# A change to a kernel

A Trainium2 kernel in raw Bass for eight cores. Each change is traced through the code before it is run; then its result is given, and at the end why.

## The inputs

From the reference program:

~~~python
kernel_name = 'mk_conv_seq_d2_conv_nchw64_r2_8c1685'
~~~

The reference program's inputs, by name, type and shape, before any split over the cores:

~~~text
x: float32 [32, 32, 32, 32]
L0_conv_pe_g: float32 [32]
L0_conv_pe_b: float32 [32]
L0_conv_norm1_g: float32 [2, 32]
L0_conv_norm1_b: float32 [2, 32]
L0_conv_qkv_w: float32 [2, 32, 96]
L0_conv_qkv_b: float32 [2, 96]
L0_conv_proj_w: float32 [2, 32, 32]
L0_conv_proj_b: float32 [2, 32]
L0_conv_rpb: float32 [2, 225, 8]
L0_conv_norm2_g: float32 [2, 32]
L0_conv_norm2_b: float32 [2, 32]
L0_conv_fc1_w: float32 [2, 32, 64]
L0_conv_fc1_b: float32 [2, 64]
L0_conv_fc2_w: float32 [2, 64, 32]
L0_conv_fc2_b: float32 [2, 32]
L1_conv_Wg: float32 [16, 32]
L1_conv_bg: float32 [16]
L1_conv_Wz: float32 [32, 16]
L1_conv_bz: float32 [32]
~~~

## The kernel

This version passes the check below. Parts that the changes do not touch are left out, as marked.

~~~python
from contextlib import ExitStack
import numpy as np
import concourse.bass as bass
from concourse import mybir
F32 = mybir.dt.float32
F32R = mybir.dt.float32r
ACT = mybir.ActivationFunctionType
ALU = mybir.AluOpType
AX_X = mybir.AxisListType.X
P = 128
CORES = 8
C, SIDE = 32, 32
QUAD = P // C
IMGS = QUAD
TOK = SIDE * SIDE
WS, SHIFT, NH = 8, 4, 8
HD = C // NH
WTOK = WS * WS
SCALE = HD ** -0.5
HID = 2 * C
CI = C // 2
EPS = 1e-5
HALF = 512
HALVES = TOK // HALF
UNITS0 = (SIDE // WS) * (SIDE // (2 * WS))
GCOL = 32
EXP_AND_LN, GELU = 6, 10
def shape_constants():
    p = np.arange(P)
    f = np.float32
# ... lines 31 to 44 stand in the diff
    cols["head8"] = ((p[:, None] % C) // HD == np.arange(NH)[None]).astype(f)
    x = p % 32
# ... lines 47 to 54 left out
    for r in range(P):
        j, half, t, h = r // 64, r // 32 % 2, r % 32 // NH, r % NH
# ... lines 57 to 88 left out
    at, spans = 0, {}
# ... lines 90 to 100 left out
    cols = {"pe_g": images(w["pe_g"]), "pe_b": images(w["pe_b"])}
    for b in range(2):
        for name, key, at in (("n1g", "norm1_g", 0), ("n1b", "norm1_b", 0), ("n2g", "norm2_g", 0), ("n2b", "norm2_b", 0),
                              ("qb", "qkv_b", 0), ("kb", "qkv_b", C), ("vb", "qkv_b", 2 * C), ("pb", "proj_b", 0),
                              ("f2b", "fc2_b", 0), ("f1b0_", "fc1_b", 0), ("f1b1_", "fc1_b", C)):
# ... lines 106 to 120 left out
    table = w["rpb"].transpose(0, 2, 1)
# ... lines 122 to 125 left out
def build(nc, x, consts, spans, weights, places, biases, out):
    ctx = ExitStack()
    with ctx:
        def sb(name, shape, dt=F32, where=ctx):
            return where.enter_context(nc.sbuf_tensor(name, shape, dt))
        def sem(name):
            return ctx.enter_context(nc.semaphore(name))
        ps = ctx.enter_context(nc.psum_tensor("ps", [P, 8, HALF], F32))
        xa = sb("xa", [P, TOK])
        xb = sb("xb", [P, TOK])
        cst = sb("cst", [P, consts.shape[1]])
        def const(name):
            return cst[:, spans[name][0]:spans[name][1]]
        ident, centre = const("ident"), const("centre")
# ... lines 140 to 142 left out
        def v(name):
            return wts[:, places[name][0]:places[name][1]]
        byq = sb("byq", [P, 2, NH * WTOK])
# ... lines 146 to 159 stand in the diff
        wg1 = sb("wg1", [P, GCOL])
        wghi = sb("wghi", [P, GCOL], F32R)
# ... lines 162 to 175 left out
        nd2 = sb("nd2", [P, 2, 2 * P])
        rcp = sb("rcp", [P, 2, P])
# ... lines 178 to 185 stand in the diff
        qx = sb("qx", [P, 2, 2, NH, WTOK])
# ... lines 187 to 191 left out
        hn = sb("hn", [P, TOK])
# ... lines 193 to 204 left out
        s_const = sem("s_const")
        s_x = [sem(f"s_x{h}") for h in range(HALVES)]
        s_wts, s_rest, s_bm, s_biask = (
            sem("s_wts"), sem("s_rest"), sem("s_bm"), [sem(f"s_biask{b}") for b in range(2)])
        p_set, p_mask, s_onehot, s_ind, s_gw, s_bq0, s_bk0 = [sem(n) for n in (
# ... lines 210 to 219 stand in the diff
        (n_hi, n_lo, n_mx, n_red, n_m8, n_mt, n_cr, n_g, n_gv, n_s, n_exp, n_pv, n_y, n_z, n_nd, n_rcp, n_tmp,
         n_res, n_zero) = [sem("n_" + n) for n in (
             "hi lo mx red m8 mt cr g gv s exp pv y z nd rcp tmp res zero".split())]
        n_ops = [sem(f"n_ops{i}") for i in range(QUAD)]
        n_c = [sem(f"n_c{u}") for u in range(HALVES * IMGS)]
        n_first = [sem(f"n_first{n}") for n in range(2)]
        n_xq = [sem(f"n_xq{u}") for u in range(HALVES * IMGS)]
        n_out = [sem(f"n_out{n}") for n in range(2)]
        def after(eng, signal, count):
            if count > 0:
                eng.wait_ge(signal, count)
# ... lines 231 to 329 stand in the diff
                return [(0, WS, WS * it)]
            if it < SIDE // WS - 1:
                return [(0, WS, WS * it + SHIFT)]
            return [(0, SHIFT, SIDE - SHIFT), (SHIFT, SHIFT, 0)]
# ... lines 334 to 346 stand in the diff
                return None
            it, k = divmod(u % UNITS0, 2)
# ... lines 349 to 355 left out
        def att_tensor(pe, u0, n, mlp, ahead, src):
            blk = u0 // n
            end = u0 + n
            def values(u, b, keyed):
                pe.wait_ge(a_hs, u + 1)
                pe.wait_ge(a_k32, keyed)
                after(pe, a_vx, u)
                nc.tensor.matmul(ps[:, 0, P:2 * P], hs[:, u % 3, :], wv[:, blk].rearrange("p i c -> p (i c)"),
                                 start=True, stop=True).then_inc(a_v, 1)
# ... lines 365 to 371 stand in the diff
                                 start=True, stop=True).then_inc(a_qk, 1)
            def max_scores(u, b, at):
# ... lines 374 to 421 left out
            def project(u, b, valued):
                pe.wait_ge(a_ots, u + 1)
                pe.wait_ge(a_vx, valued)
                if not last_of_block(u):
                    after(pe, a_res, u)
                for w in range(2):
                    for i in range(IMGS):
# ... lines 429 to 469 stand in the diff
                    max_scores(u + 1, 1 - b, 2)
                if u > u0:
                    denominators(u - 1, 1 - b)
# ... lines 473 to 489 stand in the diff
            end = u0 + n
            def queries(u, b):
# ... lines 492 to 494 left out
                nc.scalar.activation(q32[:, b], pq, ACT.Identity, bias=fold(blk, 0)).then_inc(a_q32, 1)
# ... lines 496 to 501 left out
            def max_queries(u, b):
                act.wait_ge(a_q32, u + 1)
                after(act, a_mx, 4 * u - 4)
                for a in range(2):
                    for j in range(2):
                        r = slice(64 * a + C * j, 64 * a + C * j + C)
                        op = nc.scalar.activation(pairs(qm, b, a)[r, :, j], q32[r, b], ACT.Copy)
                op.then_inc(a_qm, 1)
# ... lines 510 to 513 left out
            def values(u, b):
                act.wait_ge(a_v, u + 1)
                after(act, a_pv, u - 1)
                for w in range(2):
                    r = slice(64 * w, 64 * w + 64)
                    for e in range(2):
                        at = 8 * e + HD * w
                        op = nc.scalar.activation(
                            vx[r, b].rearrange("p i (g e) c -> p i g e c", e=2)[:, :, :, e, at:at + HD],
                            pvv[r, :, :, e], ACT.Copy)
                op.then_inc(a_vx, 1)
            def sums_copy(u, b):
                act.wait_ge(a_pv, u + 1)
                after(act, a_ots, u - 1)
                nc.scalar.activation(nd[:, b].rearrange("p i n -> p (i n)"), po, ACT.Copy).then_inc(a_nd, 1)
            def invert_sums(u, b):
                act.wait_ge(a_den, u + 1)
                after(act, a_rden, u)
                nc.scalar.activation(lden[:], pdn, ACT.Ln).then_inc(a_ld, 1)
                act.wait_ge(a_ld, u + 1)
                after(act, a_ots, u - 1)
                nc.scalar.activation(rden[:, b].rearrange("p i n -> p (i n)"), lden[:], ACT.Exp, scale=-1.0)\
# ... lines 536 to 554 stand in the diff
                    queries(u + 2, b)
                    keys(u + 2, b)
                if u > u0:
                    invert_sums(u - 1, 1 - b)
                if u + 1 < end:
# ... lines 560 to 573 stand in the diff
            end = u0 + n
            def spread(u, b):
                dve.wait_ge(a_q32, u + 1)
                after(dve, a_s, 4 * u - 4)
                nc.vector.tensor_tensor(
                    qx[:, b], q32[:, b].unsqueeze(2).broadcast_to([P, 2, NH, WTOK]),
                    head8.unsqueeze(1).unsqueeze(3).broadcast_to([P, 2, NH, WTOK]), ALU.mult).then_inc(a_qx, 1)
# ... lines 581 to 593 left out
            def max_spread(u, b):
# ... lines 595 to 598 left out
                nc.vector.tensor_tensor(mxx[:, b].rearrange("p h (s n) -> p (h s) n", s=2),
                                        mrow[:, b].unsqueeze(1).broadcast_to([P, 2 * NH, 32]),
                                        const("hsel").unsqueeze(2).broadcast_to([P, 2 * NH, 32]),
                                        ALU.mult).then_inc(a_mxx, 1)
            def residual(u):
                it, b = divmod(u - u0, 2)
                dve.wait_ge(a_pr, u + 1)
                for w in range(2):
                    window = ppr(u)[:, w, :].rearrange("p (r s) -> p r s", s=WS)
                    for r, count, y in strip(blk, it):
                        at = rows[:, y:y + count, 16 * b + 8 * w:16 * b + 8 * w + 8]
                        op = nc.vector.scalar_tensor_tensor(at, window[:, r:r + count], fold(blk, 3), at,
                                                            ALU.add, ALU.add)
# ... lines 612 to 646 stand in the diff
            blk = u0 // n
            def stage(u, it, keyed):
                pool.wait_ge(s_norm[half_of(blk, u)], norm + 1)
# ... lines 650 to 700 left out
        def pool_settle(pool, op):
            pool_steps[0] += 1
# ... lines 703 to 709 stand in the diff
            return mm
        def fold_tensor(blk):
            nc.tensor.matmul(pfold(blk)[:, 16:16 + C], const("sel")[0:C, :], v(f"rp{blk}")[0:C, :], start=True, stop=True)
            for c in range(3):
                fold_product(blk, c, v(f"rq{blk}")[0:C, c * C:(c + 1) * C], v(f"n1b{blk}")[0:C])
            for f in range(2):
# ... lines 716 to 725 stand in the diff
            for c, name in ((1, "kb"), (2, "vb"), (4, "f1b0_"), (5, "f1b1_")):
# ... lines 727 to 748 stand in the diff
                for e in range(2):
# ... lines 750 to 753 left out
        def attention_onehots(dve):
# ... lines 755 to 757 left out
            for a in range(2):
                other = slice(64 - 64 * a, 128 - 64 * a)
# ... lines 760 to 763 left out
        def bias_masked(kind):
            to, plain = bmq[:, kind], byq[:, 1].rearrange("p (h m) -> p h m", h=NH)
# ... lines 766 to 769 left out
        def bias_high(act):
            act.wait_ge(s_byk, 64)
            nc.scalar.activation(bst[:], byk[:], ACT.Copy).then_inc(s_byhi, 1)
        def bias_low(dve):
            dve.wait_ge(s_byhi, 1)
# ... lines 775 to 786 stand in the diff
                to = kbx[other].rearrange("p b (w a) h m -> p b a w (h m)", a=2)[:, b, a, ws]
                biases_of = bmq[other, kind].rearrange("p h m -> p (h m)").unsqueeze(1)\
                    .broadcast_to([64, ws.stop - ws.start, NH * WTOK])
                sp.dma_start(to.bitcast(F32), biases_of.bitcast(F32)).then_inc(s_biask[b], 16)
# ... lines 791 to 798 left out
        def split(dve, h):
# ... lines 800 to 818 left out
        py = ps[:, 6, :]
# ... lines 820 to 837 left out
        def nl_tensor(pe):
            def max_scores(m):
                i, s = divmod(m, 2 * BLOCKS)
                if s == 0:
                    pe.wait_ge(n_ops[i], OPERANDS)
                if m in (AHEAD, BLOCKS):
                    for signal in n_first:
                        pe.wait_ge(signal, 1 + m // BLOCKS)
# ... lines 846 to 853 stand in the diff
                after(pe, n_cr, u)
# ... lines 855 to 857 left out
            def values(i):
                pe.wait_ge(n_cr, 2 * i + 1)
                for m in range(BLOCKS):
                    mm = nc.tensor.matmul(pg[:, m, :], lop[:, i, m * P:(m + 1) * P], gw[:], start=True, stop=True)
                mm.then_inc(n_g, 1)
# ... lines 863 to 878 left out
            def finish(u):
# ... lines 880 to 884 left out
                for o, w in ((pnum, v("wz")), (pden, const("den"))):
                    for q in range(QUAD):
                        mm = nc.tensor.matmul(o[C * q:C * q + C, :], w, ys[:, u % 2, q * P:(q + 1) * P],
                                              start=True, stop=True)
                mm.then_inc(n_z, 1)
            def rest():
                for step in range(STEPS):
                    e = step - LEAD
                    if AHEAD <= step < SCORES:
                        max_scores(step)
                    if AHEAD <= step < LEAD:
                        keep_clock(6, 1)
                    if 0 <= e < SCORES:
                        exp_scores(e)
                    if (q := one_of(e - SUMS_LAG - QUEUED + 1, QUEUED, 2 * PARTS)) is not None:
                        sums(q // 2, q % 2)
                    if (u := one_of(step - ROWS_AT, BLOCKS, PARTS)) is not None:
# ... lines 902 to 907 left out
        def add_tokens(engine, u):
            t = tmp[:, u % 2, :].rearrange("p (y x) -> p y x", x=SIDE)
            own = xq[:, u, :].rearrange("p (y x) -> p y x", x=SIDE)
            for x0, x1 in ((0, SIDE - SHIFT), (SIDE - SHIFT, SIDE)):
                tx = (x0 + SHIFT) % SIDE
# ... lines 913 to 928 left out
            def invert_sums(u, part):
                at = part * P // 2
                if part == 0:
                    dve.wait_ge(n_nd, u + 1)
                    after(dve, n_tmp, u - 1)
                nc.vector.reciprocal(rcp[:, u % 2, at:at + P // 2], nd2[:, u % 2, P + at:P + at + P // 2])\
                    .then_inc(n_rcp, 1)
# ... lines 936 to 1052 left out
        def _(sp):
            sp.dma_start(cst[:, 0:FIRST_CONSTS], consts[:, 0:FIRST_CONSTS]).then_inc(s_const, 16)
            sp.dma_start(wts[:], weights).then_inc(s_wts, 16)
            sp.dma_start(cst[:, FIRST_CONSTS:], consts[:, FIRST_CONSTS:]).then_inc(s_rest, 16)
            for n in range(2):
                for r in range(2):
# ... lines 1059 to 1064 stand in the diff
            bias_rows(sp, 0, slice(0, 2), PLAIN)
            bias_rows(sp, 1, slice(0, 1), PLAIN)
            bias_rows(sp, 1, slice(1, 2), RIGHT)
            sp.wait_ge(a_mx, 4 * (TOTAL - 3))
            bias_rows(sp, 0, slice(0, 2), BELOW)
            sp.wait_ge(a_mx, 4 * (TOTAL - 2))
# ... lines 1071 to 1073 left out
            for n in range(2):
                sp.wait_ge(n_out[n], 16 * QUAD * PARTS // 2)
        @block.gpsimd
        def _(pool):
# ... lines 1078 to 1086 stand in the diff
                pool.wait_ge(a_kb, 2 * min(u + 3, UNITS0))
# ... lines 1088 to 1093 stand in the diff
            pool.wait_ge(s_gw, 1)
            def rows_beside(u):
                tile, i = ((lop, 1.0), (rop, 0.0))[u % 2], u // 2
                if i < IMGS:
                    pool.wait_ge(a_kb, 2 * min(UNITS0 + u + 3, 2 * UNITS0))
                    pool.wait_ge(a_hs, min(UNITS0 + u + 4, 2 * UNITS0))
                    pool.wait_ge(a_ots, UNITS0 + max(u - 1, 0))
                    nc.gpsimd.memset(tile[0][3 * C:P, i].bitcast(F32), tile[1]).then_inc(n_zero, 1)
                    pool.wait_ge(n_zero, u + 1)
            att_pool(pool, UNITS0, UNITS0, xa, 3, rows_beside)
            nl_pool(pool)
# ... lines 1105 to 1172 stand in the diff
            max_scores_ahead, rest = nl_tensor(pe)
            for m in range(AHEAD - 1):
                max_scores_ahead(m)
            contract(pe, 1, 1)
            max_scores_ahead(AHEAD - 1)
            keep_clock(7, 10)
            rest()
        @block.scalar
        def _(act):
            x_q = x.rearrange("i c h w -> (i c) (h w)")
            for h in range(HALVES):
                act.dma_start(half_cols(xa, h), x_q[:, h * HALF:(h + 1) * HALF]).then_inc(s_x[h], 16)
            for r in range(2):
# ... lines 1186 to 1230 stand in the diff
            table(EXP_AND_LN)
            for h in range(HALVES):
                act.wait_ge(s_mres[h], 2)
            nl_scalar(act)
        @block.vector
        def _(dve):
# ... lines 1237 to 1264 stand in the diff
            mlp_residual(dve, 1, 1)
# ... lines 1266 to 1280 left out
    columns, places, biases = lay_out(named)
# ... lines 1282 to 1288 left out
~~~

## The check

Each version is built for the chip and then run in the instruction-level simulator with its race detector on. The run must end, and the outputs must be finite and agree with the reference within bounds. A version can fail by a data race, a semaphore race, a deadlock, NaN or inf, wrong values, a read of memory that it has not written, or a refusal by the build. The simulator fills memory that was never written with NaN and refuses most reads of bytes that still belong to an earlier tile.

## Change 1, to the kernel above

~~~diff
--- before.py
+++ after.py
@@ -31,14 +31,7 @@
     cols = {}
     same = (p[:, None] // C == p[None, :] // C).astype(f)
     cols["centre"] = np.eye(P, dtype=f) - same / f(C)
-    varsel = np.zeros((P, C), f)
-    varsel[p, p // C] = f(1) / f(C)
-    cols["varsel"] = varsel
-    spread = np.zeros((P, QUAD, QUAD, C), f)
-    for t in range(QUAD):
-        for i in range(QUAD):
-            spread[C * t + i, t, i] = 1
-    cols["spread"] = spread.reshape(P, QUAD * P)
+    cols["share"] = np.full((P, C), f(1) / f(C))
     cols["eps"] = np.full((P, 1), EPS, f)
     cols["onehot"] = np.tile(np.eye(WTOK, dtype=f), (2, 2))
     cols["img4"] = (p[:, None] // C == np.arange(QUAD)[None]).astype(f)
@@ -146,14 +139,13 @@
         byk = sb("byk", [P, 2, NH * WTOK])
         bmq = sb("bmq", [P, 4, NH, WTOK], F32R)
         bst = sb("bst", [P, 2, NH * WTOK], F32R)
-        sc1 = sb("sc1", [P, 2, 3 * C])
-        sc2 = sb("sc2", [P, 2, HID])
+        byr = sb("byr", [P, NH * WTOK], F32R)
+        gained = sb("gained", [P, 2, 3 * C + HID])
+        level = sb("level", [P, 2, 3 * C + HID])
         wq = sb("wq", [P, 2, QUAD, C])
         wk = sb("wk", [P, 2, QUAD, C])
         wv = sb("wv", [P, 2, QUAD, C])
         wp = sb("wp", [P, 2, 2, C])
-        w1 = sb("w1", [P, 2, 2, QUAD, C])
-        w2 = sb("w2", [P, 2, 2, QUAD, C])
         folds = sb("folds", [P, 2, 6])
         def fold(blk, c):
             return folds[:, blk, c:c + 1]
@@ -178,8 +170,8 @@
         tmp = sb("tmp", [P, 2, P])
         res = sb("res", [P, 2, P // SIDE, SIDE])
         sq = sb("sq", [P, HALVES, HALF])
-        sd = sb("sd", [P, HALVES, P])
-        rs = sb("rs", [P, HALVES, P])
+        lnv = sb("lnv", [P, HALVES, HALF])
+        rs = sb("rs", [P, HALVES, HALF])
         ge = sb("ge", [P, 2, 2, HALF])
         qm = sb("qm", [P, 2, 4, 2, WTOK], F32R)
         kbx = sb("kbx", [P, 2, 4, NH, WTOK], F32R)
@@ -210,10 +202,10 @@
             "p_set", "p_mask", "s_onehot", "s_ind", "s_gw", "s_bq0", "s_bk0")]
         s_byk, s_byhi, s_bst = sem("s_byk"), sem("s_byhi"), sem("s_bst")
         s_foldmm, s_fold, s_set = sem("s_foldmm"), sem("s_fold"), sem("s_set")
-        s_wset = sem("s_wset")
-        (s_cen, s_kept, s_sq, s_var, s_sd, s_rstd, s_bc, s_norm, s_aff, s_f1, s_gelu, s_f2, s_mres) = [
+        s_wset, s_gain, s_lvl, s_level, s_byr = [sem(n) for n in "s_wset s_gain s_lvl s_level s_byr".split()]
+        (s_cen, s_al, s_sq, s_var, s_ln, s_rstd, s_norm, s_aff, s_f1, s_gelu, s_f2, s_mres) = [
             [sem(f"s_{n}{h}") for h in range(HALVES)]
-            for n in "cen kept sq var sd rstd bc norm aff f1 gelu f2 mres".split()]
+            for n in "cen al sq var ln rstd norm aff f1 gelu f2 mres".split()]
         (a_hs, a_qk, a_v, a_q32, a_k32, a_qm, a_kb, a_qx, a_vx, a_mx, a_red, a_mt, a_mxx, a_s, a_exp,
          a_pv, a_nd, a_den, a_ld, a_rden, a_ots, a_pr, a_res, a_kbd) = [sem("a_" + n) for n in (
              "hs qk v q32 k32 qm kb qx vx mx red mt mxx s exp pv nd den ld rden ots pr res kbd".split())]
@@ -231,99 +223,114 @@
         def units(n, body):
             for i in range(n):
                 body(i // 2, i % 2, lambda off: 0 <= i + off < n)
-        varsel = const("varsel")
-        spread = const("spread").rearrange("p (t n) -> p t n", t=QUAD)
+        share = const("share")
         def half_cols(t, h):
             return t[:, h * HALF:(h + 1) * HALF]
         def turned(h):
             first = h * HALF + SHIFT * SIDE
             count = min(HALF, TOK - first)
             return [(first, count, 0)] + [(0, HALF - count, count)] * (count < HALF)
-        def token_half(n, h):
-            return turned(h) if n == 4 else [(h * HALF, HALF, 0)]
-        def norm_banks(n, h):
-            if h == 0 and n in (2, 4):
-                return 2, 2, 2
-            if (n, h) == (3, 0):
-                return 1, 7, 4
-            if (n, h) == (3, 1):
-                return 6, 6, 6
-            return 2 * h, 2 * h + 1, 4 + h
-        def pcen(n, h):
-            return ps[:, norm_banks(n, h)[0], :]
-        def pvar(n, h):
-            return ps[:, norm_banks(n, h)[1], 0:P]
-        def pbc(n, h):
-            return ps[:, norm_banks(n, h)[2], :]
+        centres = ps[:, 4:8, 0:P]
+        spreads = ps[:, 4:8, P:2 * P]
+        def quarter(n, h, j):
+            return (h * HALF + j * P + (SHIFT * SIDE if n == 4 else 0)) % TOK
         def centred(pe, n, h, src):
-            for first, count, to in token_half(n, h):
-                mm = nc.tensor.matmul(pcen(n, h)[:, to:to + count], centre, src[:, first:first + count], start=True, stop=True)
+            for j in range(QUAD):
+                at = quarter(n, h, j)
+                for i in range(QUAD):
+                    r = slice(C * i, C * i + C)
+                    mm = nc.tensor.matmul(centres[C * j:C * j + C, i], centre[r, r], src[r, at:at + P], start=True, stop=True)
             mm.then_inc(s_cen[h], 1)
         def variances(pe, n, h):
             pe.wait_ge(s_sq[h], n + 1)
-            for t in range(QUAD):
-                mm = nc.tensor.matmul(pvar(n, h)[C * t:C * t + C], varsel, sq[:, h, t * P:(t + 1) * P],
-                                      start=True, stop=True)
+            for i in range(QUAD):
+                for j in range(QUAD):
+                    r = slice(C * j, C * j + C)
+                    mm = nc.tensor.matmul(spreads[C * i:C * i + C, j], share[r], sq[r, h, i * P:(i + 1) * P],
+                                          start=True, stop=True)
             mm.then_inc(s_var[h], 1)
-        def factors(pe, n, h):
-            pe.wait_ge(s_rstd[h], n + 1)
-            for t in range(QUAD):
-                mm = nc.tensor.matmul(pbc(n, h)[:, t * P:(t + 1) * P], spread[:, t], rs[:, h], start=True, stop=True)
-            mm.then_inc(s_bc[h], 1)
+        def aligned(h):
+            return ps[:, 2 + h, :]
+        def centred_aligned(pe, h):
+            nc.tensor.matmul(aligned(h), centre, half_cols(xa, h), start=True, stop=True).then_inc(s_al[h], 1)
         def keep_clock(bank, n):
             for _ in range(n):
                 nc.tensor.matmul(ps[:, bank, 0:P], centre, centre, start=True, stop=True)
         def squares(act, n, h):
             act.wait_ge(s_cen[h], n + 1)
-            nc.scalar.activation(sq[:, h], pcen(n, h), ACT.Square).then_inc(s_sq[h], 1)
+            nc.scalar.activation(sq[:, h].rearrange("p (i t) -> p i t", i=QUAD), centres, ACT.Square).then_inc(s_sq[h], 1)
         def deviations(act, n, h):
             act.wait_ge(s_var[h], n + 1)
-            nc.scalar.activation(sd[:, h], pvar(n, h), ACT.Ln, bias=const("eps")).then_inc(s_sd[h], 1)
-            act.wait_ge(s_sd[h], n + 1)
-            nc.scalar.activation(rs[:, h], sd[:, h], ACT.Exp, scale=-0.5).then_inc(s_rstd[h], 1)
-        def kept(act, n, h, dst):
-            act.wait_ge(s_cen[h], n + 1)
-            nc.scalar.activation(half_cols(dst, h), pcen(n, h), ACT.Copy).then_inc(s_kept[h], 1)
-        def normalised(dve, n, h, dst):
-            dve.wait_ge(s_bc[h], n + 1)
-            dve.wait_ge(s_kept[h], n + 1)
-            nc.vector.tensor_tensor(half_cols(dst, h), half_cols(dst, h), pbc(n, h), ALU.mult).then_inc(s_norm[h], 1)
+            nc.scalar.activation(lnv[:, h].rearrange("p (j t) -> p j t", j=QUAD), spreads, ACT.Ln,
+                                 bias=const("eps")).then_inc(s_ln[h], 1)
+            act.wait_ge(s_ln[h], n + 1)
+            after(act, s_norm[h], n)
+            nc.scalar.activation(rs[:, h], lnv[:, h], ACT.Exp, scale=-0.5).then_inc(s_rstd[h], 1)
+        def normalised(dve, n, h, src, dst):
+            dve.wait_ge(s_rstd[h], n + 1)
+            at = quarter(n, h, 0)
+            count = min(HALF, TOK - at)
+            for first, to, size in ((at, 0, count), (0, count, HALF - count)):
+                if size:
+                    o = slice(h * HALF + to, h * HALF + to + size)
+                    op = nc.vector.tensor_tensor(dst[:, o], src[:, first:first + size], rs[:, h, to:to + size], ALU.mult)
+            op.then_inc(s_norm[h], 1)
         def embedded(dve, h):
+            dve.wait_ge(s_al[h], 1)
+            dve.wait_ge(s_rstd[h], 1)
+            nc.vector.scalar_tensor_tensor(half_cols(xa, h), aligned(h), v("pe_g"), rs[:, h], ALU.mult, ALU.mult)\
+                .then_inc(s_norm[h], 1)
             dve.wait_ge(s_norm[h], 1)
-            nc.vector.tensor_scalar(half_cols(xa, h), half_cols(xa, h), v("pe_g"), v("pe_b"),
-                                    ALU.mult, ALU.add).then_inc(s_aff[h], 1)
+            nc.vector.tensor_scalar(half_cols(xa, h), half_cols(xa, h), v("pe_b"), None, ALU.add).then_inc(s_aff[h], 1)
         def table(number):
             nc.scalar.add_instruction(mybir.InstLoadActFuncSet(name=nc.get_next_instruction_name(), act_func_set_id=number))
         def hidden(h, f):
-            return ps[:, 2 + f if h else 3 - f, :]
+            return ps[:, (2, 4)[h] + f, :]
+        def folded(h):
+            return ps[:, (2, 6)[h]:(4, 8)[h], 0:HALF // 2]
         def expand(pe, blk, h):
             pe.wait_ge(s_norm[h], 2 * blk + 3)
-            for f in range(2):
-                nc.tensor.matmul(hidden(h, f), w1[:, blk, f].rearrange("p a b -> p (a b)"),
-                                 half_cols(hn, h), start=True, stop=True).then_inc(s_f1[h], 1)
+            for i in range(QUAD):
+                for f in range(2):
+                    r, o = slice(C * i, C * i + C), C * ((i + f) % QUAD)
+                    at = 3 * C + C * f
+                    mm = nc.tensor.matmul(hidden(h, f)[o:o + C], level[r, blk, at:at + C], half_cols(hn, h)[r],
+                                          start=True, stop=True)
+            mm.then_inc(s_f1[h], 1)
         def gelu(act, blk, h, f):
-            act.wait_ge(s_f1[h], 2 * blk + f + 1)
+            act.wait_ge(s_f1[h], blk + 1)
             nc.scalar.activation(ge[:, h, f, :], hidden(h, f), ACT.Gelu,
                                  bias=fold(blk, 4 + f)).then_inc(s_gelu[h], 1)
         def contract(pe, blk, h):
             pe.wait_ge(s_gelu[h], 2 * blk + 2)
-            for f in range(2):
-                mm = nc.tensor.matmul(ps[:, 4 + h, :], w2[:, blk, f].rearrange("p a b -> p (a b)"), ge[:, h, f, :],
-                                      start=(f == 0), stop=(f == 1))
+            for first in range(2):
+                for i in range(QUAD):
+                    for part in range(2):
+                        f = (first + part) % 2
+                        g = C * ((i + f) % QUAD)
+                        mm = nc.tensor.matmul(folded(h)[C * i:C * i + C, part], v(f"r2{blk}")[g:g + C, C * f:C * f + C],
+                                              ge[g:g + C, h, f, part * (HALF // 2):(part + 1) * (HALF // 2)],
+                                              start=(first == 0), stop=(first == 1))
             mm.then_inc(s_f2[h], 1)
         def mlp_residual(dve, blk, h):
             dve.wait_ge(s_f2[h], blk + 1)
-            bank = ps[:, 4 + h, :]
             if blk == 1:
-                for first, count, to in turned(h):
-                    own = xb[:, first:first + count]
-                    op = nc.vector.scalar_tensor_tensor(own, bank[:, to:to + count], v("f2b1"), own, ALU.add, ALU.add)
+                for part in range(2):
+                    at = (h * HALF + part * (HALF // 2) + SHIFT * SIDE) % TOK
+                    pieces = [(at, 0, min(HALF // 2, TOK - at))]
+                    if at + HALF // 2 > TOK:
+                        pieces.append((0, TOK - at, at + HALF // 2 - TOK))
+                    for first, to, size in pieces:
+                        own = xb[:, first:first + size]
+                        op = nc.vector.scalar_tensor_tensor(own, folded(h)[:, part, to:to + size], v("f2b1"), own, ALU.add, ALU.add)
                 op.then_inc(s_mres[h], 1)
                 return
-            bank, from_rows, to_rows = [t.rearrange("p (y x) -> p y x", x=SIDE) for t in (bank, half_cols(xa, h), half_cols(xb, h))]
-            for x0, x1, tx in ((SHIFT, SIDE, 0), (0, SHIFT, SIDE - SHIFT)):
-                op = nc.vector.scalar_tensor_tensor(to_rows[:, :, tx:tx + x1 - x0], bank[:, :, x0:x1], v("f2b0"),
-                                                    from_rows[:, :, x0:x1], ALU.add, ALU.add)
+            for part in range(2):
+                o = slice(h * HALF + part * (HALF // 2), h * HALF + (part + 1) * (HALF // 2))
+                bank, from_rows, to_rows = [t.rearrange("p (y x) -> p y x", x=SIDE) for t in (folded(h)[:, part], xa[:, o], xb[:, o])]
+                for x0, x1, tx in ((SHIFT, SIDE, 0), (0, SHIFT, SIDE - SHIFT)):
+                    op = nc.vector.scalar_tensor_tensor(to_rows[:, :, tx:tx + x1 - x0], bank[:, :, x0:x1], v("f2b0"),
+                                                        from_rows[:, :, x0:x1], ALU.add, ALU.add)
             op.then_inc(s_mres[h], 1)
         def strip(blk, it):
             if blk == 0:
@@ -334,13 +341,13 @@
         pq = ps[:, 0, 0:P].rearrange("p (w n) -> p w n", w=2)
         pvv = ps[:, 0, P:2 * P].rearrange("p (i g e d) -> p i g e d", i=IMGS, e=2, d=HD)
         pk = ps[:, 0, 2 * P:3 * P].rearrange("p (w n) -> p w n", w=2)
-        EXP_BANKS = (1, 4, 5, 7)
+        EXP_BANKS = (4, 5, 6, 7)
         TILES = (0, 2, 1, 3)
         def last_of_block(u):
             return u % UNITS0 == UNITS0 - 1
-        po, pdn = ps[:, 6, 0:256], ps[:, 6, 256:512]
+        po, pdn = ps[:, 1, 0:256], ps[:, 1, 256:512]
         def ppr(u):
-            bank, at = (6, 0) if last_of_block(u) else (0, 3 * P)
+            bank, at = (1, 0) if last_of_block(u) else (0, 3 * P)
             return ps[:, bank, at:at + P].rearrange("p (w n) -> p w n", w=2)
         def masked_kind(u):
             if u < UNITS0:
@@ -365,7 +372,7 @@
             def queries_keys(u, b):
                 pe.wait_ge(a_hs, u + 1)
                 after(pe, a_k32, u)
-                after(pe, a_vx, min(u - 1, end) if u > u0 + 1 else u)
+                after(pe, a_vx, u - 1 if u > u0 + 1 else u)
                 after(pe, a_res, u - 4)
                 nc.tensor.matmul(ps[:, 0, 0:P], wq[:, blk].rearrange("p i c -> p (i c)"), hs[:, u % 3, :], start=True, stop=True)
                 nc.tensor.matmul(ps[:, 0, 2 * P:3 * P], wk[:, blk].rearrange("p i c -> p (i c)"), hs[:, u % 3, :],
@@ -429,41 +436,29 @@
                         mm = nc.tensor.matmul(ppr(u)[C * i:C * i + C, w, :], wp[:, blk, w, :], ots[:, b, i, :],
                                               start=True, stop=True)
                 mm.then_inc(a_pr, 1)
-            values(u0, 0, u0)
             queries_keys(u0, 0)
+            values(u0, 0, u0 + 1)
             ahead(0)
-            pe.wait_ge(a_vx, u0 + 1)
             queries_keys(u0 + 1, 1)
             if blk == 0:
-                keep_clock(7, 4)
-            for at in range(2):
-                if blk == 1:
-                    pe.wait_ge(s_gelu[1], at + 1)
+                keep_clock(1, 6)
+                pe.wait_ge(s_bk0, 64)
+            for at in range(4):
                 max_scores(u0, 0, at)
-            ahead(1)
-            max_scores(u0, 0, 2)
-            max_scores(u0, 0, 3)
-            if blk == 0:
-                keep_clock(7, 4)
+                if at == 1:
+                    ahead(1)
             ahead(2)
-            ahead(3)
-            if blk == 1:
-                pe.wait_ge(s_mres[1], 1)
             for u in range(u0, end):
                 b = u % 2
                 if u == end - 1:
-                    pe.wait_ge(a_red, 4 * end)
-                    pe.wait_ge(a_res, u0 + n // 2)
-                    centred(pe, mlp, 0, src)
+                    pe.wait_ge(s_ln[0], mlp + 1)
                 exp_scores(u, b)
-                if u == u0:
-                    ahead(4)
                 if u + 1 < end:
                     max_scores(u + 1, 1 - b, 0)
                     max_scores(u + 1, 1 - b, 1)
                 else:
-                    pe.wait_ge(s_kept[0], mlp + 1)
-                    variances(pe, mlp, 0)
+                    pe.wait_ge(a_red, 4 * end)
+                    expand(pe, blk, 0)
                 if u + 2 < end:
                     queries_keys(u + 2, b)
                 if u + 1 < end:
@@ -473,17 +468,22 @@
                 if u + 1 < end:
                     values(u + 1, 1 - b, min(u + 3, end))
                     max_scores(u + 1, 1 - b, 3)
+                if u == end - 2:
+                    pe.wait_ge(a_exp, 4 * u + 4)
+                    pe.wait_ge(a_res, u0 + n // 2)
+                    centred(pe, mlp, 0, src)
                 sums(u, b)
+                if u == end - 2:
+                    variances(pe, mlp, 0)
                 if u - 2 >= u0:
                     project(u - 2, b, min(u + 2, end))
             denominators(end - 1, 1)
-            factors(pe, mlp, 0)
-            expand(pe, blk, 0)
-            pe.wait_ge(a_res, end - 2)
             project(end - 2, 0, end)
-            keep_clock(5, 5)
             contract(pe, blk, 0)
-            keep_clock(5, 6)
+            if blk == 0:
+                pe.wait_ge(s_mres[0], 1)
+                centred(pe, 3, 0, xb)
+                variances(pe, 3, 0)
             project(end - 1, 1, end)
         def att_scalar(act, u0, n, mlp, ahead):
             blk = u0 // n
@@ -536,19 +536,15 @@
                     .then_inc(a_rden, 1)
             queries(u0, 0)
             keys(u0, 0)
+            max_queries(u0, 0)
             values(u0, 0)
-            max_queries(u0, 0)
             ahead(0)
             queries(u0 + 1, 1)
             keys(u0 + 1, 1)
             max_queries(u0 + 1, 1)
             ahead(1)
-            ahead(2)
             for u in range(u0, end):
                 b = u % 2
-                if u == end - 1:
-                    squares(act, mlp, 0)
-                    kept(act, mlp, 0, hn)
                 for i in range(IMGS):
                     exps(u, b, i)
                 if u + 2 < end:
@@ -560,14 +556,16 @@
                     values(u + 1, 1 - b)
                 if u + 2 < end:
                     max_queries(u + 2, b)
-                if u == end - 1:
+                if u == end - 2:
+                    squares(act, mlp, 0)
+                sums_copy(u, b)
+                if u == end - 2:
                     deviations(act, mlp, 0)
-                sums_copy(u, b)
-            invert_sums(end - 1, 1)
             table(GELU)
             for f in range(2):
                 gelu(act, blk, 0, f)
             table(EXP_AND_LN)
+            invert_sums(end - 1, 1)
         def att_vector(dve, u0, n, tokens, mlp, ahead):
             rows = tokens[:].rearrange("p (y x) -> p y x", x=SIDE)
             blk = u0 // n
@@ -612,35 +610,30 @@
                 op.then_inc(a_res, 1)
             ahead(0)
             first_keys(u0)
-            if blk == 0:
-                spread(u0, 0)
+            spread(u0, 0)
             for at in range(4):
                 maxima(u0, 0, at)
-                if at == 1:
-                    ahead(1)
+            ahead(1)
             max_spread(u0, 0)
-            if blk == 1:
-                spread(u0, 0)
             ahead(2)
             for u in range(u0, end):
                 b = u % 2
+                if u == end - 1:
+                    normalised(dve, mlp, 0, tokens, hn)
                 if u - 3 >= u0:
                     residual(u - 3)
-                if u == u0:
-                    ahead(3)
                 if u + 1 < end:
                     spread(u + 1, 1 - b)
                     for at in range(4):
                         maxima(u + 1, 1 - b, at)
                     max_spread(u + 1, 1 - b)
             residual(end - 3)
-            normalised(dve, mlp, 0, hn)
+            residual(end - 2)
+            mlp_residual(dve, blk, 0)
             dve.wait_ge(a_rden, end)
             dve.wait_ge(a_nd, end)
             dve.wait_ge(a_ots, end - 1)
             nc.vector.tensor_tensor(ots[:, 1], nd[:, 1], rden[:, 1], ALU.mult).then_inc(a_ots, 1)
-            residual(end - 2)
-            mlp_residual(dve, blk, 0)
             residual(end - 1)
         def att_pool(pool, u0, n, normed, norm, between):
             rows = normed[:].rearrange("p (y x) -> p y x", x=SIDE)
@@ -703,7 +696,7 @@
             op.then_inc(p_set, 1)
             pool.wait_ge(p_set, pool_steps[0])
         def pfold(blk):
-            return ps[:, 6 + blk, 0:64]
+            return ps[:, 0, 64 * blk:64 * blk + 64]
         def fold_product(blk, to, w, vector):
             for i in range(QUAD):
                 mm = nc.tensor.matmul(pfold(blk)[C * i:C * i + C, to:to + 1], w, vector, start=True, stop=True)
@@ -716,10 +709,10 @@
                 mm = fold_product(blk, 4 + f, v(f"r1{blk}")[0:C, f * C:(f + 1) * C], v(f"n2b{blk}")[0:C])
             mm.then_inc(s_foldmm, 1)
         def fold_values(pe, blk):
-            pe.wait_ge(s_fold, blk + 1)
+            pe.wait_ge(s_fold, 2)
             fold_product(blk, 8, v(f"rp{blk}")[0:C, :], folds[0:C, blk, 2:3]).then_inc(s_foldmm, 1)
         def fold_vector(dve, blk):
-            dve.wait_ge(s_foldmm, blk + 1)
+            dve.wait_ge(s_foldmm, 2)
             for j in range(2):
                 nc.vector.tensor_scalar(wp[:, blk, j, :], pfold(blk)[:, 16:16 + C], const("jsel")[:, j:j + 1], None, ALU.mult)
             nc.vector.tensor_scalar(fold(blk, 0), pfold(blk)[:, 0:1], v(f"qb{blk}"), SCALE, ALU.add, ALU.mult)
@@ -727,22 +720,31 @@
                 op = nc.vector.tensor_scalar(fold(blk, c), pfold(blk)[:, c:c + 1], v(f"{name}{blk}"), None, ALU.add)
             op.then_inc(s_fold, 1)
         def fold_last(dve, blk):
-            dve.wait_ge(s_foldmm, blk + 3)
+            dve.wait_ge(s_foldmm, 4)
             nc.vector.tensor_scalar(fold(blk, 3), pfold(blk)[:, 8:9], v(f"pb{blk}"), None, ALU.add).then_inc(s_fold, 1)
         def weights_pool(pool, blk):
-            nc.gpsimd.tensor_scalar(sc1[:, blk, 0:C], v(f"rq{blk}")[:, 0:C], v(f"n1g{blk}"), SCALE, ALU.mult, ALU.mult)
-            nc.gpsimd.tensor_scalar(sc1[:, blk, C:3 * C], v(f"rq{blk}")[:, C:3 * C], v(f"n1g{blk}"), 0.0, ALU.mult, ALU.add)
-            pool_settle(pool, nc.gpsimd.tensor_scalar(sc2[:, blk], v(f"r1{blk}"), v(f"n2g{blk}"), 0.0, ALU.mult, ALU.add))
             own = img4.unsqueeze(2).broadcast_to([P, QUAD, C])
-            nc.gpsimd.tensor_tensor(wq[:, blk], sc1[:, blk, 0:C].unsqueeze(1).broadcast_to([P, QUAD, C]), own, ALU.mult)
-            nc.gpsimd.tensor_tensor(wk[:, blk], sc1[:, blk, C:2 * C].unsqueeze(1).broadcast_to([P, QUAD, C]), own, ALU.mult)
-            nc.gpsimd.tensor_tensor(wv[:, blk], sc1[:, blk, 2 * C:3 * C].unsqueeze(1).broadcast_to([P, QUAD, C]), own, ALU.mult)
-            for f in range(2):
-                nc.gpsimd.tensor_tensor(w1[:, blk, f], sc2[:, blk, f * C:f * C + C].unsqueeze(1).broadcast_to([P, QUAD, C]),
-                                        own, ALU.mult)
-                op = nc.gpsimd.tensor_tensor(
-                    w2[:, blk, f], v(f"r2{blk}")[:, f * C:f * C + C].unsqueeze(1).broadcast_to([P, QUAD, C]), own, ALU.mult)
+            pool.wait_ge(s_level, blk + 1)
+            for n, w in enumerate((wq, wk, wv)):
+                op = nc.gpsimd.tensor_tensor(w[:, blk], level[:, blk, C * n:C * n + C].unsqueeze(1).broadcast_to([P, QUAD, C]),
+                                             own, ALU.mult)
             op.then_inc(s_wset, 1)
+        def gains(pool, blk):
+            g = gained[:, blk]
+            nc.gpsimd.tensor_scalar(g[:, 0:C], v(f"rq{blk}")[:, 0:C], v(f"n1g{blk}"), SCALE, ALU.mult, ALU.mult)
+            nc.gpsimd.tensor_scalar(g[:, C:3 * C], v(f"rq{blk}")[:, C:3 * C], v(f"n1g{blk}"), 0.0, ALU.mult, ALU.add)
+            nc.gpsimd.tensor_scalar(g[:, 3 * C:], v(f"r1{blk}"), v(f"n2g{blk}"), 0.0, ALU.mult, ALU.add).then_inc(s_gain, 1)
+        def plevel(blk):
+            return ps[:, 1, 256 * blk:256 * blk + 3 * C + HID]
+        def level_tensor(pe):
+            pe.wait_ge(s_gain, 2)
+            for blk in range(2):
+                mm = nc.tensor.matmul(plevel(blk), centre, gained[:, blk], start=True, stop=True)
+            mm.then_inc(s_lvl, 1)
+        def level_copies(act):
+            act.wait_ge(s_lvl, 1)
+            for blk in range(2):
+                nc.scalar.activation(level[:, blk], plevel(blk), ACT.Copy).then_inc(s_level, 1)
         def attention_zeros(pool):
             pool_settle(pool, nc.gpsimd.memset(vx[:].rearrange("p b t h e -> p (b t h e)"), 0.0))
             for j in range(2):
@@ -775,12 +777,15 @@
             nc.vector.tensor_tensor(bst[64:P], byk[64:P], bst[64:P].bitcast(F32), ALU.subtract).then_inc(s_bst, 1)
         def bias_by_query(act):
             act.wait_ge(s_bq0, 32)
+            nc.scalar.activation(byr[:], byq[:, 0], ACT.Copy).then_inc(s_byr, 1)
+        def bias_rows_plain(sp):
+            sp.wait_ge(s_byr, 1)
             for a in range(2):
                 other = slice(64 - 64 * a, 128 - 64 * a)
-                op = nc.scalar.activation(
-                    kbx[other].rearrange("p b (w a) h m -> p (b w) a (h m)", a=2)[:, :, a],
-                    byq[other, 0].unsqueeze(1).broadcast_to([64, 4, NH * WTOK]), ACT.Copy)
-            op.then_inc(s_bk0, 1)
+                for b in range(2):
+                    to = kbx[other].rearrange("p b (w a) h m -> p b a w (h m)", a=2)[:, b, a]
+                    sp.dma_start(to.bitcast(F32), byr[other].unsqueeze(1).broadcast_to([64, 2, NH * WTOK]).bitcast(F32))\
+                        .then_inc(s_bk0, 16)
         def bias_rows(sp, b, ws, kind):
             for a in range(2):
                 other = slice(64 - 64 * a, 128 - 64 * a)
@@ -846,8 +851,6 @@
                 after(pe, n_red, m - 2)
                 scores(ps[:, m % 3, :], lop[0:P - 1], rop[0:P - 1], i, *block_and_half(m)).then_inc(n_mx, 1)
             def max_scores_ahead(m):
-                if m == 2:
-                    pe.wait_ge(s_gelu[1], 4)
                 max_scores(m)
             def max_rows(u):
                 pe.wait_ge(n_m8, u + 1)
@@ -1059,6 +1062,7 @@
                     sp.dma_start(byk[64 * r:64 * r + 64, n], biases[n, 1]).then_inc(s_byk, 16)
             for r in range(2):
                 sp.dma_start(byq[64 * r:64 * r + 64, 1], biases[1, 0]).then_inc(s_bm, 16)
+            bias_rows_plain(sp)
             RIGHT, BELOW, BOTH, PLAIN = range(4)
             sp.wait_ge(p_mask, 4)
             sp.wait_ge(a_mx, 4 * UNITS0)
@@ -1078,9 +1082,10 @@
             pool_settle(pool, attention_zeros(pool))
             pool.wait_ge(s_const, CONST_LOADED)
             pool.wait_ge(s_wts, 16)
+            for blk in range(2):
+                gains(pool, blk)
             pool.wait_ge(s_rest, 16)
             weights_pool(pool, 0)
-            weights_pool(pool, 1)
             def between(u):
                 if u == 0:
                     pool.wait_ge(s_bm, 32)
@@ -1088,6 +1093,9 @@
                 if u < 4:
                     bias_masked(u).then_inc(p_mask, 1)
                     pool.wait_ge(p_mask, u + 1)
+                if u == 4:
+                    weights_pool(pool, 1)
+                    pool.wait_ge(s_wset, 2)
             att_pool(pool, 0, UNITS0, xb, 1, between)
             pool.wait_ge(a_ots, UNITS0)
             value_weights(pool)
@@ -1105,68 +1113,62 @@
         @block.tensor
         def _(pe):
             pe.wait_ge(s_const, CONST_LOADED)
-            keep_clock(5, 4)
-            for h in range(HALVES):
-                pe.wait_ge(s_x[h], 16)
-                centred(pe, 0, h, xa)
-            for h in range(HALVES):
-                variances(pe, 0, h)
-            keep_clock(5, 3)
-            for h in range(HALVES):
-                factors(pe, 0, h)
+            keep_clock(1, 6)
+            pe.wait_ge(s_x[0], 16)
+            centred(pe, 0, 0, xa)
+            centred_aligned(pe, 0)
+            variances(pe, 0, 0)
+            pe.wait_ge(s_x[1], 16)
+            pe.wait_ge(s_ln[0], 1)
+            centred(pe, 0, 1, xa)
+            centred_aligned(pe, 1)
+            variances(pe, 0, 1)
+            level_tensor(pe)
+            pe.wait_ge(s_aff[0], 1)
+            pe.wait_ge(s_ln[1], 1)
+            centred(pe, 1, 0, xa)
+            variances(pe, 1, 0)
             pe.wait_ge(s_rest, 16)
-            pe.wait_ge(s_wts, 16)
             fold_tensor(0)
-            for h in range(HALVES):
-                pe.wait_ge(s_aff[h], 1)
-                centred(pe, 1, h, xa)
             fold_tensor(1)
-            for h in range(HALVES):
-                variances(pe, 1, h)
-            keep_clock(5, 3)
+            pe.wait_ge(s_aff[1], 1)
+            pe.wait_ge(s_ln[0], 2)
+            centred(pe, 1, 1, xa)
+            variances(pe, 1, 1)
             for blk in range(2):
                 fold_values(pe, blk)
-            for h in range(HALVES):
-                factors(pe, 1, h)
+            pe.wait_ge(s_level, 2)
+            keep_clock(1, 3)
             pe.wait_ge(s_wset, 1)
             pe.wait_ge(s_fold, FOLDED)
             pe.wait_ge(s_onehot, 1)
-            pe.wait_ge(s_ind, 1)
-            pe.wait_ge(s_bk0, 1)
-            pe.wait_ge(s_bst, 1)
-            att_tensor(pe, 0, UNITS0, 2, lambda step: None, xa)
-            pe.wait_ge(s_mres[0], 1)
-            centred(pe, 3, 0, xb)
+            def first_scores(step):
+                if step == 2:
+                    pe.wait_ge(s_ind, 1)
+                    pe.wait_ge(s_bst, 1)
+                    pe.wait_ge(s_ln[1], 2)
+            att_tensor(pe, 0, UNITS0, 2, first_scores, xa)
             pe.wait_ge(a_res, UNITS0)
+            pe.wait_ge(s_ln[0], 4)
             centred(pe, 2, 1, xa)
-            variances(pe, 3, 0)
             variances(pe, 2, 1)
-            keep_clock(6, 4)
-            factors(pe, 3, 0)
-            keep_clock(6, 6)
             pe.wait_ge(s_wset, 2)
             def second_half(step):
                 if step == 0:
-                    factors(pe, 2, 1)
-                    keep_clock(7, 4)
+                    pe.wait_ge(s_ln[1], 3)
                     expand(pe, 0, 1)
                 elif step == 1:
                     contract(pe, 0, 1)
-                elif step == 2:
+                else:
                     pe.wait_ge(s_mres[1], 1)
                     centred(pe, 3, 1, xb)
-                elif step == 3:
-                    pe.wait_ge(s_kept[1], 4)
                     variances(pe, 3, 1)
-                else:
-                    factors(pe, 3, 1)
+                    pe.wait_ge(s_ln[1], 4)
             att_tensor(pe, UNITS0, UNITS0, 4, second_half, xb)
             pe.wait_ge(a_res, 2 * UNITS0)
             centred(pe, 4, 1, xb)
             variances(pe, 4, 1)
-            keep_clock(7, 5)
-            factors(pe, 4, 1)
-            keep_clock(7, 3)
+            pe.wait_ge(s_ln[1], 5)
             expand(pe, 1, 1)
             pe.wait_ge(n_zero, 2 * IMGS)
             pe.wait_ge(s_gw, 1)
@@ -1186,45 +1188,39 @@
                 act.dma_start(byq[64 * r:64 * r + 64, 0], biases[0, 0]).then_inc(s_bq0, 16)
             table(EXP_AND_LN)
             act.wait_ge(s_const, CONST_LOADED)
-            for n in range(2):
-                for h in range(HALVES):
-                    squares(act, n, h)
-                for h in range(HALVES):
-                    deviations(act, n, h)
-                for h in range(HALVES):
-                    kept(act, n, h, (xa, xb)[n])
-                if n == 0:
-                    bias_by_query(act)
+            for h in range(HALVES):
+                squares(act, 0, h)
+                deviations(act, 0, h)
+            level_copies(act)
+            bias_by_query(act)
+            squares(act, 1, 0)
+            deviations(act, 1, 0)
+            squares(act, 1, 1)
+            deviations(act, 1, 1)
             act.wait_ge(s_rest, 16)
             nc.scalar.activation(cls[:], const("cls"), ACT.Copy)
             nc.scalar.activation(off[:], const("off").rearrange("p (t n) -> p t n", t=3), ACT.Copy)
             nc.scalar.activation(ind[:], const("ind").rearrange("p (t n) -> p t n", t=4), ACT.Copy).then_inc(s_ind, 1)
             bias_high(act)
             act.wait_ge(s_fold, FOLDED)
-            act.wait_ge(s_wset, 1)
             act.wait_ge(s_onehot, 1)
             att_scalar(act, 0, UNITS0, 2, lambda step: None)
             squares(act, 3, 0)
+            deviations(act, 3, 0)
             squares(act, 2, 1)
-            deviations(act, 3, 0)
-            kept(act, 3, 0, xa)
             deviations(act, 2, 1)
-            kept(act, 2, 1, hn)
-            table(GELU)
             def second_half(step):
                 if step == 0:
+                    table(GELU)
                     for f in range(2):
                         gelu(act, 0, 1, f)
                     table(EXP_AND_LN)
-                elif step == 1:
+                else:
                     squares(act, 3, 1)
-                else:
-                    kept(act, 3, 1, xa)
                     deviations(act, 3, 1)
             att_scalar(act, UNITS0, UNITS0, 4, second_half)
             squares(act, 4, 1)
             deviations(act, 4, 1)
-            kept(act, 4, 1, hn)
             table(GELU)
             for f in range(2):
                 gelu(act, 1, 1, f)
@@ -1237,28 +1233,26 @@
             attention_onehots(dve)
             dve.wait_ge(s_wts, 16)
             for h in range(HALVES):
-                normalised(dve, 0, h, xa)
                 embedded(dve, h)
             dve.wait_ge(s_rest, 16)
+            normalised(dve, 1, 0, xa, xb)
             for blk in range(2):
                 fold_vector(dve, blk)
+            normalised(dve, 1, 1, xa, xb)
             for blk in range(2):
                 fold_last(dve, blk)
-            for h in range(HALVES):
-                normalised(dve, 1, h, xb)
             bias_low(dve)
             att_vector(dve, 0, UNITS0, xa, 2, lambda step: None)
-            normalised(dve, 3, 0, xa)
+            normalised(dve, 3, 0, xb, xa)
+            normalised(dve, 2, 1, xa, hn)
             def second_half(step):
-                if step == 0:
-                    normalised(dve, 2, 1, hn)
-                elif step == 1:
+                if step == 1:
                     mlp_residual(dve, 0, 1)
-                elif step == 3:
-                    normalised(dve, 3, 1, xa)
+                elif step == 2:
+                    normalised(dve, 3, 1, xb, xa)
             att_vector(dve, UNITS0, UNITS0, xb, 4, second_half)
             split(dve, 0)
-            normalised(dve, 4, 1, hn)
+            normalised(dve, 4, 1, xb, hn)
             maxima_ahead, rest = nl_vector(dve)
             for m in range(AHEAD - 1):
                 maxima_ahead(m)
~~~

### Trace

1. The diff, in order.
- Constants: `varsel` and `spread` go, `share` [128,32] comes.
- SBUF: `byr`, `gained`, `level`, `lnv` and a wider `rs` come; `sc1`, `sc2`, `w1`, `w2`, `sd` go.
- Semaphores: `s_kept`, `s_sd`, `s_bc` go; `s_al`, `s_ln`, `s_gain`, `s_lvl`, `s_level`, `s_byr` come.
- Norms use banks 4-7: `centres` columns 0:128, `spreads` 128:256. `aligned(h)` is bank 2+h.
- MLP: `hidden(0)` banks 2,3; `hidden(1)` banks 4,5; `folded(0)` banks 2,3; `folded(1)` banks 6,7, columns 0:256.
- Attention: `EXP_BANKS` 4-7, `po`/`pdn` bank 1, last `ppr` bank 1; centring, expansion and projection move.
- `pfold` goes to bank 0, `plevel` to bank 1; plain bias rows go by DMA.
- `max_scores_ahead` loses its `s_gelu[1]` wait; the prologue and `second_half` are rewritten.

2. Is the new norm arithmetic right? `centred` puts image i, quarter j at partitions 32j, bank 4+i. `squares` keeps that as columns i*128. `variances` takes rows 32j and writes partitions 32i, bank 4+j, so the result is aligned again. For n=4, h=1 the quarters start at 640, 768, 896, 0; `normalised` has pieces (640,0,384) and (0,384,128). The missing mean subtraction is in `level` = centre times `gained`. It agrees.

3. Who guards banks 4-7 and `rs` between norms? In the prologue `centred(0,1)` follows `s_ln[0]>=1`, `centred(1,0)` follows `s_ln[1]>=1`, and `centred(1,1)` follows `s_ln[0]>=2`. `variances` waits `s_sq`. The Exp waits `s_norm[h]>=n`; for n=3, h=0 that is 3, given by `normalised(2,0)`. Each overwrite has a wait.

4. Are the new reads written first? `gains` follows `s_wts`. `level_tensor` waits `s_gain>=2`, `level_copies` waits `s_lvl`, and `weights_pool` waits `s_level>=blk+1`. The removed PE wait on `s_wts` is covered by `s_aff[0]`, whose Vector chain began behind `s_wts`. `byr` follows `s_bq0>=32`; four DMAs of 16 give the `s_bk0>=64` that PE waits for before `max_scores`. The DMA source may repeat. Folding in bank 0: Vector waits `s_foldmm>=2`, PE waits `s_fold>=2`, and `fold_last` waits 4. These counts meet.

5. Does block 0 (u 0..7) deadlock? At u=6 PE waits `a_exp>=28` and `a_res>=4`. `residual(3)` is at Vector's u=6 and needs `project(3)`, issued at PE's u=5. ACT then runs `squares`, `sums_copy` and `deviations`, and PE at u=7 waits `s_ln[0]>=3`. `expand` at u=7 waits for 32 reductions and `s_norm[0]>=3`, from Vector's u=7. In the tail, `project(6)` and `contract` precede `s_mres[0]`, which Vector gives before waiting for the last `a_ots`. ACT reaches `squares(3,0)` after `invert_sums(7)`. No cycle appears.

6. Does the earlier `mlp_residual(dve,0,0)` overwrite `xb` while Pool stages it? `residual(end-2)` needs `project(end-2)`, and PE issued that after `queries_keys(end-1)` had waited `a_hs>=end`. Staging is over. The dropped `a_res` wait before `project(end-2)` stands inside `project`: `after(pe, a_res, u)`, with u=end-2.

7. Tiled MLP. `expand` sends image i to partitions 32((i+f)%4), and `contract` reads the same g. Within one accumulating pass each output bank and quadrant gets one row tile. The second pass returns to a quadrant from another row tile, eight matmuls later; on array tile (1,0) it must follow the matmul of the first pass that used the same tile. The Trainium skill (PSUM) warns of simultaneous row tiles in one bank; its measured error is per bank × quadrant. Since matmuls start and end in program order, this is a risk but not an established fault. `start` on the first pass clears only its own quadrant of its own bank.

8. Block 1's second half: `expand(0,1)` in banks 4,5 and `contract(0,1)` in 6,7. `ahead(2)` waits `s_mres[1]>=1` before `centred(3,1)` writes 4-7, then `s_ln[1]>=4` before `exp_scores`. Thus `folded(1)` is read before reuse here.

9. What uses bank 7 after the last contraction? Unchanged PE lines: `contract(pe, 1, 1)`, `max_scores_ahead(AHEAD - 1)`, `keep_clock(7, 10)`, `rest()`. The first now writes `ps[:, 6:8, 0:256]`, so part 1 is bank 7, columns 0:256. Before the change its output was bank 5. `keep_clock` does `nc.tensor.matmul(ps[:, bank, 0:P], centre, centre, start=True, stop=True)` ten times, into bank 7 columns 0:128.

10. Does anything hold those ten matmuls until Vector has read bank 7? The reader is `mlp_residual(dve, 1, 1)`: it waits `s_f2[1]>=2`, the increment on `contract`'s last matmul, and reads `folded(h)[:, part, ...]`. Its completion signal is `s_mres[1]`. Between `contract` and `keep_clock`, PE has only `max_scores(AHEAD-1)`. That waits `n_ops` only for s==0, `n_first` only for m in (AHEAD, BLOCKS), and `after(pe, n_red, m - 2)`. The reductions it asks for come from the `maxima_ahead` calls before the residual on Vector, so they say nothing of `s_mres[1]`. `keep_clock` has no wait. These PE writes follow one another in issue order, so `centre` times `centre` can replace the contraction's first 128 columns while Vector is still to read them; it is also a PE write against a Vector read in one bank and quadrant.

11. Other late banks: `max_scores_ahead(2)` in bank 2 follows `a_res>=16`, which comes after Vector's read of `folded(0)`, so the removed `s_gelu[1]` wait costs nothing. `keep_clock(6,1)` in `rest` comes after `max_scores(AHEAD)` and its `n_first` waits, whose producers are left out.

12. Weighing: norm, fold, weight and bias handovers close. The row-tile use is only a risk. The bank 7 overlap has no ordering on any schedule, so the race detector should report the `keep_clock(7, 10)` write against the residual's read; damaged values would be its later symptom. The forecast is a data race in PSUM.

Verdict before the run: it fails with a data race (chance of passing: 6 in 100).

### Result

The version failed with a data race.

~~~text
PsumBankConflict: PSUM bank conflict (core 0): PE WRITE(ps) and the earlier PE WRITE(ps) both use PSUM bank 2, partitions 0-31, and nothing orders them: the earlier instruction is PE instruction #742 and engine PE is only synchronized with PE instructions through #732. PSUM collision: two Tensor Engine matmuls from different row tiles (stationary operands at SBUF partitions 0 and 32, tiling mode 32x32) write the same PSUM bank quadrant (partitions 0-31 and 0-31) without ordering. The PE array runs different row tiles of one tiling mode concurrently; on trn2 this is NRT error 1004 (PSUM_COLLISION) at 4 or more fp32 columns per matmul and silently wrong sums at 1-2 columns.
Prior Instruction I-1554 :  PE Matmult wait:S[s_gelu0]>=2 out=[dt.float32@ps_set+1024:[[4096, 32], [1, 256]]] in=[dt.float32@ge_set:[[2048, 32], [1, 256]], dt.float32@wts_set+205:[[600, 32], [1, 32]]] start_tensor_calc=True stop_tensor_calc=False tile_size=(32, 32) tile_position=(0, 0) 
Current Instruction I-1562 :  PE Matmult out=[dt.float32@ps_set+1024:[[4096, 32], [1, 256]]] in=[dt.float32@ge_set+66048:[[2048, 32], [1, 256]], dt.float32@wts_set+19437:[[600, 32], [1, 32]]] start_tensor_calc=False stop_tensor_calc=True tile_size=(32, 32) tile_position=(32, 0) 
~~~

## Trying a fix

The message names two PE writes to bank 2, partitions 0-31: tile_position (0, 0) with start True, then (32, 0) with start False. They are from `contract(pe, blk, 0)`. For i=0, part=0, `first=0` gives f=0, g=0; `first=1` gives f=1, g=32. Step 7 took issue order as enough, but PE is synchronised only through #732 and the earlier write is #742. The new tiled `contract` set this off; every quadrant of both parts has it. A repair can make PE wait for the first pass's completion; a separate semaphore leaves the counts of `s_f2` alone. Step 10's bank 7 overlap is real too. Bank 5 is free there after `s_gelu[1]>=4`, and `rest` also warms bank 6, now part 0, so a wait for `s_mres[1]` belongs before it.

~~~diff
--- before.py
+++ after.py
@@ -204,7 +204,7 @@
         s_foldmm, s_fold, s_set = sem("s_foldmm"), sem("s_fold"), sem("s_set")
         s_wset, s_gain, s_lvl, s_level, s_byr = [sem(n) for n in "s_wset s_gain s_lvl s_level s_byr".split()]
-        (s_cen, s_al, s_sq, s_var, s_ln, s_rstd, s_norm, s_aff, s_f1, s_gelu, s_f2, s_mres) = [
+        (s_cen, s_al, s_sq, s_var, s_ln, s_rstd, s_norm, s_aff, s_f1, s_gelu, s_pass, s_f2, s_mres) = [
             [sem(f"s_{n}{h}") for h in range(HALVES)]
-            for n in "cen al sq var ln rstd norm aff f1 gelu f2 mres".split()]
+            for n in "cen al sq var ln rstd norm aff f1 gelu pass f2 mres".split()]
         (a_hs, a_qk, a_v, a_q32, a_k32, a_qm, a_kb, a_qx, a_vx, a_mx, a_red, a_mt, a_mxx, a_s, a_exp,
          a_pv, a_nd, a_den, a_ld, a_rden, a_ots, a_pr, a_res, a_kbd) = [sem("a_" + n) for n in (
@@ -312,4 +312,7 @@
                                               ge[g:g + C, h, f, part * (HALF // 2):(part + 1) * (HALF // 2)],
                                               start=(first == 0), stop=(first == 1))
+                if first == 0:
+                    mm.then_inc(s_pass[h], 1)
+                    pe.wait_ge(s_pass[h], blk + 1)
             mm.then_inc(s_f2[h], 1)
         def mlp_residual(dve, blk, h):
@@ -1178,5 +1181,6 @@
             contract(pe, 1, 1)
             max_scores_ahead(AHEAD - 1)
-            keep_clock(7, 10)
+            keep_clock(5, 10)
+            pe.wait_ge(s_mres[1], 2)
             rest()
         @block.scalar
~~~

The last matmul of the first pass raises `s_pass[h]`, and PE waits for `blk + 1`, so all eight first writes are complete before another row tile returns to their quadrants. Each half contracts once per block, so the counts meet. The wait for `s_mres[1]>=2` needs only `contract(pe, 1, 1)` and earlier reductions, so no cycle appears. Two semaphores are added. The main risk is a further bank conflict, hidden so far, in left-out attention or closing lines. Chance of passing: 77 in 100.

The patched version passed the check.

The run confirms the patched version under the check; it was not run on a chip. The `s_pass` wait cures the reported fault and gives up overlap between the passes. The bank 5 move and the `s_mres[1]` wait were not tested alone. "so a wait for `s_mres[1]` belongs before it" rests on left-out producers of `n_first`, which may already order that read; the wait may hold PE more than needed.

## Why change 1 failed

The deciding rule is in the message and the Trainium skill (PSUM): row tiles of one tiling mode run concurrently, and software must order their writes to one bank × quadrant. Before the change, `contract` used the full block-diagonal `w2`, so both matmuls spanned all rows and no second row tile existed.

On a chip the skill measured error 1004 at 4 or more columns, and this matmul has 256. Whether a pair eight matmuls apart overlaps in time was not run.

The trace in hindsight. The forecast of a data race in PSUM was right, but by a wrong cause: it rested on steps 9, 10 and 12 (bank 7), not on the reported pair. Step 7 reached that pair and let it go.

Step 7: "Since matmuls start and end in program order, this is a risk but not an established fault" draws a false conclusion from a true premise: matmuls of two row tiles can start and end in that order and still run at the same time, so queue order does not keep their writes apart, and the check refuses the pair. Its remark on array tile (1,0) is true but does not help. The first-pass matmul on that tile is i=0, part 1, which writes bank 3; following it does not order the second pass behind the matmul on tile (0,0) that wrote bank 2.

Step 12: "The row-tile use is only a risk" is false. It is the fault reported. The expectation that the detector would report the `keep_clock(7, 10)` write against the residual's read was not met either.

The bank 7 overlap of step 10 also stands in the failing version, and no run reported it. The patched version lacks it: `keep_clock(5, 10)` avoids banks 6 and 7, and PE waits for `s_mres[1]` before `rest()`. That wait also covers `keep_clock(6, 1)`, whose `n_first` producers step 11 could not see.

To carry over. When a full-array matmul is split into smaller array tiles, list the row tile of every write to each PSUM bank and quadrant, across accumulation passes too. Where two row tiles of one tiling mode meet there, look for a semaphore wait or an explicit drain between them, since PE queue order does not count.
